# First full version of a pre-norm graph-attention layer in raw Bass: a streaming masked-matmul fast path with hand-placed semaphores, plus a general softmax branch behind a runtime flag

A Trainium2 kernel in raw Bass, reviewed for correctness before it was run.

## The reference

~~~python
import numpy as np
import jax
import jax.numpy as jnp
def _softmax(x, axis=-1):
    return jax.nn.softmax(x, axis=axis)
def _gelu(x):
    return jax.nn.gelu(x, approximate=True)
def _silu(x):
    return jax.nn.silu(x)
def _sigmoid(x):
    return jax.nn.sigmoid(x)
def _layernorm(x, axis=-1, eps=1e-5):
    m = jnp.mean(x, axis=axis, keepdims=True)
    v = jnp.var(x, axis=axis, keepdims=True)
    return (x - m) / jnp.sqrt(v + eps)
def _scatter_add(tgt, idx, src, axis=0):
    return tgt.at[idx].add(src)
def _segment_sum(src, seg, n):
    return jax.ops.segment_sum(src, seg, n)
kernel_name = 'mk_adj_preln_d1_adj_256_27b13c'
def setup_inputs(seed: int = 0):
    np.random.seed(seed)
    _w = jnp.asarray
    def _rec_inputs():
        import jax
        import jax.numpy as jnp
        _gk = jax.random.key(seed)
        x = -0.0005207 + 1.001 * jax.random.normal(jax.random.fold_in(_gk, 1), (8192, 256), jnp.float32)
        _w = (1.0 + jnp.arange(8192, dtype=jnp.float32)) ** -0.5
        _w = _w / _w.mean()
        _pij = jnp.clip(0.000488281 * _w[:, None] * _w[None, :], 0.0, 1.0)
        _a = jax.random.uniform(jax.random.fold_in(_gk, 2), (8192, 8192)) < _pij
        adj = _a.astype(jnp.int32)
        return x, adj
    x, adj = _rec_inputs()
    def _L0_gnn_setup():
        import jax, jax.numpy as jnp
        import numpy as np
        KEEP_RATIO = 0.5
        TEMP = 1.0
        NEG_BIG = -9000000000000000.0
        N_NODE = 8192
        FEA_DIM = 256
        HID_DIM = 128
        key = jax.random.key(seed)
        ks = jax.random.split(key, 7)
        features = jax.random.normal(ks[0], (N_NODE, FEA_DIM), dtype=jnp.float32)
        adj = jax.random.randint(ks[1], (N_NODE, N_NODE), 0, 2, dtype=jnp.int32)
        W1 = jax.random.normal(ks[2], (HID_DIM, FEA_DIM), dtype=jnp.float32) * 0.001
        b1 = jax.random.normal(ks[3], (HID_DIM,), dtype=jnp.float32) * 0.001
        W2 = jax.random.normal(ks[4], (HID_DIM, FEA_DIM), dtype=jnp.float32) * 0.001
        Ww = jax.random.normal(ks[5], (1, HID_DIM), dtype=jnp.float32) * 0.001
        bw = jax.random.normal(ks[6], (1,), dtype=jnp.float32) * 0.001
        return {'features': features, 'adj': adj, 'W1': W1, 'b1': b1, 'W2': W2, 'Ww': Ww, 'bw': bw}
    _L0_gnn_all = _L0_gnn_setup()
    _L0_gnn_in = {k: v for k, v in _L0_gnn_all.items() if k in ('W1', 'b1', 'W2', 'Ww', 'bw', )}
    del _L0_gnn_all
    return {
        "x": x,
        "adj": adj,
        "L0_gnn_W1": _L0_gnn_in["W1"],
        "L0_gnn_b1": _L0_gnn_in["b1"],
        "L0_gnn_W2": _L0_gnn_in["W2"],
        "L0_gnn_Ww": _L0_gnn_in["Ww"],
        "L0_gnn_bw": _L0_gnn_in["bw"],
    }
def reference(x, adj, L0_gnn_W1, L0_gnn_b1, L0_gnn_W2, L0_gnn_Ww, L0_gnn_bw):
    import jax
    import jax.numpy as jnp
    def _L0_gnn_ref(features, adj, W1, b1, W2, Ww, bw):
        import jax, jax.numpy as jnp
        import numpy as np
        KEEP_RATIO = 0.5
        TEMP = 1.0
        NEG_BIG = -9000000000000000.0
        N_NODE = 8192
        FEA_DIM = 256
        HID_DIM = 128
        s1 = features @ W1.T + b1
        s2 = features @ W2.T
        w = Ww[0]
        u = s1 @ w + bw[0]
        v = s2 @ w
        raw_att = u[:, None] + v[None, :]
        att = jnp.where(adj > 0, raw_att, NEG_BIG) * TEMP
        att = jax.nn.softmax(att, axis=1)
        prop_fea = att @ features
        adj_num = jnp.sum(adj, axis=1)
        adj_mask = (adj_num > 0).astype(features.dtype)[:, None]
        prop_fea = adj_mask * prop_fea + (1.0 - adj_mask) * features
        out = (1.0 - KEEP_RATIO) * prop_fea + KEEP_RATIO * features
        return out
    h = jnp.maximum(_layernorm(x, axis=-1), 0.0)
    x = x + _L0_gnn_ref(h, adj, L0_gnn_W1, L0_gnn_b1, L0_gnn_W2, L0_gnn_Ww, L0_gnn_bw)
    return x
_drawn_inputs = setup_inputs
def setup_inputs(seed=0):
    import zlib
    import numpy as np
    out = dict(_drawn_inputs(seed))
    spreads = {}
    factors = {}
    for name, (base, spread) in spreads.items():
        noise = np.random.default_rng([zlib.crc32(name.encode()), seed]).standard_normal(out[name].shape)
        drawn = base * np.exp(spread * noise) if base else spread * noise
        out[name] = jnp.asarray(drawn.astype(out[name].dtype))
    for name, factor in factors.items():
        out[name] = (out[name] * factor).astype(out[name].dtype)
    return out
~~~

## The kernel

A first version; none has passed the check yet.

Because the row term `u` cancels in the softmax, the fast path computes attention as a 0/1 adjacency mask times rows weighted by `exp(v - bound)`, with a ones column giving the denominator. Weighted rows are split into fp16 high and low parts and accumulated in eight PSUM banks per row chunk. Adjacency streams through four slots, and layernorm and weights are built during the first chunk. A norm test on the projected weights sends larger weights to a general per-row softmax program.

~~~python
import concourse.bass as bass
from concourse import mybir
from contextlib import ExitStack
P = 128
EPS = 1e-5
NEG_BIG = -9000000000000000.0
KEEP = 0.5
R_MAX = 2.75
LOG_SCALE = 7.624618986159398
TINY = 1e-30
BANKS = 8
PAIR = 2
SLOTS = 4
QUAD = 4
def fast_program(nc, x, adj_tiles, w2, ww, out, flag):
    f32, f16, i32 = mybir.dt.float32, mybir.dt.float16, mybir.dt.int32
    ALU, ACT = mybir.AluOpType, mybir.ActivationFunctionType
    N, F = x.shape
    HID = w2.shape[0]
    T = N // P
    CHUNKS = T // BANKS
    BLOCKS = T // (PAIR * SLOTS)
    TURNS = CHUNKS * BLOCKS
    C = F + 1
    CP = C + 1
    assert PAIR * SLOTS == 2 * QUAD == BANKS and N % (P * BANKS) == 0 and BLOCKS >= 2
    x_tiles = x.rearrange("(p t) f -> p t f", p=P)
    out_tiles = out.rearrange("(p t) f -> p t f", p=P)
    with ExitStack() as ctx:
        def sb(name, shape, dt):
            return ctx.enter_context(nc.sbuf_tensor(name, shape, dt))
        def sem(name):
            return ctx.enter_context(nc.semaphore(name))
        adj_sb = sb("adj_sb", [P, SLOTS, PAIR * BANKS * P], i32)
        mask = sb("mask", [P, SLOTS, PAIR * BANKS * P], f16)
        mask_tiles = mask[:, :, :].rearrange("p s (t k q) -> p s t k q", t=PAIR, k=BANKS)
        g_hi = sb("g_hi", [P, T, CP], f16)
        g_lo = sb("g_lo", [P, T, CP], f16)
        x_all = sb("x_all", [P, T, F], f32)
        h1 = sb("h1", [P, 2, QUAD, CP], f32)
        acc = sb("acc", [P, BANKS, CP], f32)
        h_rows = sb("h_rows", [P, BANKS, F], f32)
        w2_sb = sb("w2_sb", [HID, F], f32)
        w_col = sb("w_col", [HID, 1], f32)
        w_wide = sb("w_wide", [HID, P], f32)
        a2 = sb("a2", [P, F], f32)
        dump = sb("dump", [P, F], f32)
        norm2 = sb("norm2", [P, 1], f32)
        r_squared = sb("r_squared", [P, 1], f32)
        bound = sb("bound", [P, 1], f32)
        exp_bias = sb("exp_bias", [P, 1], f32)
        half_power = sb("half_power", [P, 1], f32)
        neg_half_power = sb("neg_half_power", [P, QUAD], f32)
        stats = sb("stats", [P, QUAD, 6], f32)
        mean_var = sb("mean_var", [P, 2, QUAD, 2], f32)
        var_eps = sb("var_eps", [P, 2, QUAD], f32)
        neg_mean = sb("neg_mean", [P, 2, QUAD], f32)
        rstd = sb("rstd", [P, T], f32)
        shift = sb("shift", [P, T], f32)
        v = sb("v", [P, 2, QUAD], f32)
        e = sb("e", [P, 2, QUAD], f32)
        floor_den = sb("floor_den", [P, BANKS], f32)
        inv_den = sb("inv_den", [P, BANKS], f32)
        prop_scale = sb("prop_scale", [P, BANKS], f32)
        empty_half = sb("empty_half", [P, BANKS], f32)
        h_scale = sb("h_scale", [P, BANKS], f32)
        h_shift = sb("h_shift", [P, BANKS], f32)
        ps = ctx.enter_context(nc.psum_tensor("ps", [P, BANKS, 512], f32))
        w_loaded = sem("w_loaded")
        x_full = [sem("x_full_even"), sem("x_full_odd")]
        adj_full = [sem(f"adj_full{i}") for i in range(SLOTS)]
        mask_ready = sem("mask_ready")
        mask_free = sem("mask_free")
        w_cleared = sem("w_cleared")
        w_wide_ready = sem("w_wide_ready")
        a2_in_psum = sem("a2_in_psum")
        a2_ready = sem("a2_ready")
        norm2_ready = sem("norm2_ready")
        r_squared_ready = sem("r_squared_ready")
        flag_ready = sem("flag_ready")
        powers_ready = sem("powers_ready")
        bound_ready = sem("bound_ready")
        exp_bias_ready = sem("exp_bias_ready")
        ones_ready = sem("ones_ready")
        bn_stats_done = sem("bn_stats_done")
        mean_var_done = sem("mean_var_done")
        var_eps_ready = sem("var_eps_ready")
        neg_mean_ready = sem("neg_mean_ready")
        rstd_ready = sem("rstd_ready")
        shift_ready = sem("shift_ready")
        h_ready = sem("h_ready")
        v_ready = sem("v_ready")
        e_ready = sem("e_ready")
        g_hi_ready = sem("g_hi_ready")
        g_ready = sem("g_ready")
        acc_done = sem("acc_done")
        bank_read = sem("bank_read")
        den_ready = sem("den_ready")
        inv_den_ready = sem("inv_den_ready")
        empty_ready = sem("empty_ready")
        prop_scale_ready = sem("prop_scale_ready")
        h_scale_ready = sem("h_scale_ready")
        h_rows_ready = sem("h_rows_ready")
        prop_added = sem("prop_added")
        out_ready = sem("out_ready")
        out_stored = sem("out_stored")
        block = ctx.enter_context(nc.Block())
        @block.sync
        def _(sp):
            def load_adjacency(turn, slot):
                n = turn * SLOTS + slot
                sp.dma_start(adj_sb[:, slot, :], adj_tiles[:, bass.ds(n, 1), :]).then_inc(adj_full[slot], 16)
            sp.dma_start(w_col[:, :], ww.rearrange("o h -> h o")).then_inc(w_loaded, 16)
            sp.dma_start(w2_sb[:, :], w2).then_inc(w_loaded, 16)
            for slot in range(SLOTS):
                load_adjacency(0, slot)
            with sp.Fori(1, TURNS) as turn:
                for slot in range(SLOTS):
                    sp.wait_ge(mask_ready, turn * SLOTS + slot - (SLOTS - 1))
                    load_adjacency(turn, slot)
        @block.gpsimd
        def _(pool):
            pool.memset(half_power[:, :], 0.5).then_inc(powers_ready, 1)
            pool.memset(neg_half_power[:, :], -0.5).then_inc(powers_ready, 1)
            pool.wait_ge(powers_ready, 2)
            pool.wait_ge(r_squared_ready, 1)
            pool.tensor_tensor(bound[:, :], r_squared[:, :], half_power[:, :], ALU.pow).then_inc(bound_ready, 1)
            pool.wait_ge(bound_ready, 1)
            pool.tensor_scalar(exp_bias[:, :], bound[:, :], -1.0, LOG_SCALE, ALU.mult, ALU.add).then_inc(exp_bias_ready, 1)
            with pool.Fori(0, BLOCKS) as blk:
                for half in range(2):
                    quad = blk * 2 + half
                    own = bass.ds(quad * QUAD, QUAD)
                    pool.wait_ge(var_eps_ready, quad + 1)
                    pool.tensor_tensor(rstd[:, own], var_eps[:, half, :], neg_half_power[:, :], ALU.pow).then_inc(rstd_ready, 1)
                    pool.wait_ge(neg_mean_ready, quad + 1)
                    pool.wait_ge(rstd_ready, quad + 1)
                    pool.tensor_tensor(shift[:, own], neg_mean[:, half, :], rstd[:, own], ALU.mult).then_inc(shift_ready, 1)
        @block.vector
        def _(dve):
            def statistics(quad, half):
                dve.wait_ge(x_full[half], (quad - half) * 8 + 16)
                for t in range(QUAD):
                    row = x_all[:, bass.ds(quad * QUAD + t, 1), :].rearrange("p o f -> p (o f)")
                    dve.bn_stats(stats[:, t, :], row).then_inc(bn_stats_done, 1)
                dve.wait_ge(bn_stats_done, quad * QUAD + QUAD)
                for t in range(QUAD):
                    dve.bn_aggr(mean_var[:, half, t, :], stats[:, t, :]).then_inc(mean_var_done, 1)
                dve.wait_ge(mean_var_done, quad * QUAD + QUAD)
                dve.tensor_scalar(var_eps[:, half, :], mean_var[:, half, :, 1], EPS, None, ALU.add).then_inc(var_eps_ready, 1)
                dve.tensor_scalar(neg_mean[:, half, :], mean_var[:, half, :, 0], -1.0, None, ALU.mult).then_inc(neg_mean_ready, 1)
            def make_mask(turn, slot):
                dve.wait_ge(adj_full[slot], turn * 16 + 16)
                dve.wait_ge(mask_free, turn * SLOTS + slot + 1)
                dve.tensor_scalar(mask[:, slot, :], adj_sb[:, slot, :], 0.0, None, ALU.is_gt)\
                   .then_inc(mask_ready, 1)
            def logits(quad, half):
                dve.wait_ge(h_ready, quad * QUAD + QUAD)
                for t in range(QUAD):
                    dve.scalar_tensor_tensor(out=dump[:, :], in0=h1[:, half, t, 0:F], scalar=1.0, in1=a2[:, :],
                                             op0=ALU.mult, op1=ALU.mult, accum_out=v[:, half, t:t + 1])\
                       .then_inc(v_ready, 1)
            def low_parts(quad, half):
                dve.wait_ge(g_hi_ready, quad * QUAD + QUAD)
                for t in range(QUAD):
                    own = bass.ds(quad * QUAD + t, 1)
                    dve.scalar_tensor_tensor(
                        out=g_lo[:, own, 0:C].rearrange("p o c -> p (o c)"), in0=h1[:, half, t, 0:C],
                        scalar=e[:, half, t:t + 1], in1=g_hi[:, own, 0:C].rearrange("p o c -> p (o c)"),
                        op0=ALU.mult, op1=ALU.subtract).then_inc(g_ready, 1)
            def first_chunk(blk, more):
                for half in range(2):
                    quad = blk * 2 + half
                    if half == 0 or more:
                        statistics(quad + 1, 1 - half)
                    logits(quad, half)
                    make_mask(blk, 2 * half)
                    low_parts(quad, half)
                    make_mask(blk, 2 * half + 1)
            def finish_rows(chunk):
                own = bass.ds(chunk * BANKS, BANKS)
                dve.wait_ge(bank_read, chunk * BANKS + 2 * BANKS)
                dve.tensor_scalar(floor_den[:, :], acc[:, :, F], TINY, None, ALU.max).then_inc(den_ready, 1)
                dve.tensor_scalar(empty_half[:, :], acc[:, :, F], 0.0, KEEP, ALU.is_le, ALU.mult).then_inc(empty_ready, 1)
                dve.wait_ge(den_ready, chunk + 1)
                dve.reciprocal(inv_den[:, :], floor_den[:, :]).then_inc(inv_den_ready, 1)
                dve.wait_ge(empty_ready, chunk + 1)
                dve.scalar_tensor_tensor(out=h_scale[:, :], in0=empty_half[:, :], scalar=KEEP, in1=rstd[:, own],
                                         op0=ALU.add, op1=ALU.mult).then_inc(h_scale_ready, 1)
                dve.scalar_tensor_tensor(out=h_shift[:, :], in0=empty_half[:, :], scalar=KEEP, in1=shift[:, own],
                                         op0=ALU.add, op1=ALU.mult).then_inc(h_scale_ready, 1)
                dve.wait_ge(inv_den_ready, chunk + 1)
                dve.tensor_scalar(prop_scale[:, :], inv_den[:, :], 1.0 - KEEP, None, ALU.mult).then_inc(prop_scale_ready, 1)
                dve.wait_ge(prop_scale_ready, chunk + 1)
                for k in range(BANKS):
                    row = x_all[:, bass.ds(chunk * BANKS + k, 1), :].rearrange("p o f -> p (o f)")
                    dve.scalar_tensor_tensor(out=acc[:, k, 0:F], in0=acc[:, k, 0:F], scalar=prop_scale[:, k:k + 1],
                                             in1=row, op0=ALU.mult, op1=ALU.add).then_inc(prop_added, 1)
                dve.wait_ge(prop_added, chunk * BANKS + BANKS)
                dve.wait_ge(h_rows_ready, chunk * BANKS + BANKS)
                dve.tensor_tensor(h_rows[:, :, :], acc[:, :, 0:F], h_rows[:, :, :], ALU.add).then_inc(out_ready, 1)
            dve.memset(w_wide[:, :], 1.0).then_inc(w_cleared, 1)
            dve.memset(h1[:, :, :, F:CP], 1.0).then_inc(ones_ready, 1)
            dve.wait_ge(w_loaded, 32)
            dve.wait_ge(w_cleared, 1)
            dve.tensor_scalar(w_wide[:, :], w_wide[:, :], w_col[:, 0:1], None, ALU.mult).then_inc(w_wide_ready, 1)
            dve.wait_ge(a2_in_psum, 1)
            dve.tensor_copy(a2[:, :], ps[:, 0, 0:F]).then_inc(a2_ready, 1)
            dve.wait_ge(a2_ready, 1)
            dve.sem_inc(bank_read, BANKS)
            dve.scalar_tensor_tensor(out=dump[:, :], in0=a2[:, :], scalar=1.0, in1=a2[:, :], op0=ALU.mult,
                                     op1=ALU.mult, accum_out=norm2[:, 0:1]).then_inc(norm2_ready, 1)
            dve.wait_ge(norm2_ready, 1)
            dve.tensor_scalar(r_squared[:, :], norm2[:, :], float(F), None, ALU.mult).then_inc(r_squared_ready, 1)
            dve.tensor_scalar(flag[0:1, 0:1], norm2[0:1, :], R_MAX * R_MAX / F, None, ALU.is_gt).then_inc(flag_ready, 1)
            statistics(0, 0)
            with dve.Fori(0, BLOCKS - 1) as blk:
                first_chunk(blk, True)
            first_chunk(BLOCKS - 1, False)
            with dve.Fori(1, CHUNKS) as chunk:
                for slot in range(SLOTS):
                    make_mask(chunk * BLOCKS, slot)
                finish_rows(chunk - 1)
                with dve.Fori(1, BLOCKS) as blk:
                    for slot in range(SLOTS):
                        make_mask(chunk * BLOCKS + blk, slot)
            finish_rows(CHUNKS - 1)
        @block.scalar
        def _(act):
            def load_x(quad, half):
                act.dma_start(x_all[:, bass.ds(quad * QUAD, QUAD), :], x_tiles[:, bass.ds(quad * QUAD, QUAD), :])\
                   .then_inc(x_full[half], 16)
            def make_g(blk, more):
                for half in range(2):
                    quad = blk * 2 + half
                    act.wait_ge(shift_ready, quad + 1)
                    if more:
                        load_x(quad + 2, half)
                    for t in range(QUAD):
                        at = quad * QUAD + t
                        row = x_all[:, bass.ds(at, 1), :].rearrange("p o f -> p (o f)")
                        nc.scalar.activation(h1[:, half, t, 0:F], row, ACT.Relu, bias=shift[:, bass.ds(at, 1)],
                                             scale=rstd[:, bass.ds(at, 1)]).then_inc(h_ready, 1)
                    act.wait_ge(exp_bias_ready, 1)
                    act.wait_ge(v_ready, quad * QUAD + QUAD)
                    nc.scalar.activation(e[:, half, :], v[:, half, :], ACT.Exp, bias=exp_bias[:, 0:1]).then_inc(e_ready, 1)
                    act.wait_ge(ones_ready, 1)
                    act.wait_ge(e_ready, quad + 1)
                    act.wait_ge(h_ready, quad * QUAD + QUAD)
                    for t in range(QUAD):
                        own = bass.ds(quad * QUAD + t, 1)
                        nc.scalar.activation(g_hi[:, own, 0:C].rearrange("p o c -> p (o c)"), h1[:, half, t, 0:C],
                                             ACT.Copy, scale=e[:, half, t:t + 1]).then_inc(g_hi_ready, 1)
            load_x(0, 0)
            load_x(1, 1)
            with act.Fori(0, BLOCKS - 1) as blk:
                make_g(blk, True)
            make_g(BLOCKS - 1, False)
            with act.Fori(0, CHUNKS) as chunk:
                for k in range(BANKS):
                    if k < BANKS - 1:
                        act.wait_ge(acc_done, chunk * (BANKS - 1) + k + 1)
                    else:
                        act.wait_ge(mask_free, (chunk + 1) * (BLOCKS * SLOTS) + SLOTS)
                    nc.scalar.activation(acc[:, k, 0:C], ps[:, k, 0:C], ACT.Copy).then_inc(bank_read, 1)
                act.wait_ge(h_scale_ready, chunk * 2 + 2)
                act.wait_ge(out_stored, chunk * 16)
                for k in range(BANKS):
                    row = x_all[:, bass.ds(chunk * BANKS + k, 1), :].rearrange("p o f -> p (o f)")
                    nc.scalar.activation(h_rows[:, k, :], row, ACT.Relu, bias=h_shift[:, k:k + 1],
                                         scale=h_scale[:, k:k + 1]).then_inc(h_rows_ready, 1)
                act.wait_ge(out_ready, chunk + 1)
                act.dma_start(out_tiles[:, bass.ds(chunk * BANKS, BANKS), :], h_rows[:, :, :]).then_inc(out_stored, 16)
            act.wait_ge(out_stored, CHUNKS * 16)
            act.wait_ge(flag_ready, 1)
        @block.tensor
        def _(pe):
            def product(chunk, blk, first, last):
                for slot in range(SLOTS):
                    pe.wait_ge(mask_ready, (chunk * BLOCKS + blk) * SLOTS + slot + 1)
                    pe.wait_ge(g_ready, (blk * SLOTS + slot + 1) * PAIR)
                    for k in range(BANKS):
                        if first and slot == 0:
                            pe.wait_ge(bank_read, chunk * BANKS + k + 1)
                        for t in range(PAIR):
                            tile = bass.ds(blk * (SLOTS * PAIR) + slot * PAIR + t, 1)
                            begins = first and slot == 0 and t == 0
                            ends = last and slot == SLOTS - 1 and t == PAIR - 1
                            nc.tensor.matmul(ps[:, k, 0:C], mask_tiles[:, slot, t, k, :],
                                             g_hi[:, tile, 0:C].rearrange("p o c -> p (o c)"), start=begins, stop=False)
                            done = nc.tensor.matmul(ps[:, k, 0:C], mask_tiles[:, slot, t, k, :],
                                                    g_lo[:, tile, 0:C].rearrange("p o c -> p (o c)"), start=False, stop=ends)
                            if k == BANKS - 1 and t == PAIR - 1:
                                done.then_inc(mask_free, 1)
                            elif ends:
                                done.then_inc(acc_done, 1)
            pe.sem_inc(mask_free, SLOTS)
            pe.wait_ge(w_wide_ready, 1)
            nc.tensor.matmul(ps[:, 0, 0:F], w_wide[:, :], w2_sb[:, :], start=True, stop=True).then_inc(a2_in_psum, 1)
            with pe.Fori(0, CHUNKS) as chunk:
                product(chunk, 0, True, False)
                if BLOCKS > 2:
                    with pe.Fori(1, BLOCKS - 1) as blk:
                        product(chunk, blk, False, False)
                product(chunk, BLOCKS - 1, False, True)
def general_program(nc, x, adj, w1, b1, w2, ww, bw, v_row, out):
    f32, i32 = mybir.dt.float32, mybir.dt.int32
    ALU, ACT, AX = mybir.AluOpType, mybir.ActivationFunctionType, mybir.AxisListType
    N, F = x.shape
    HID = w2.shape[0]
    B = N // P
    x_tiles = x.rearrange("(b p) f -> p b f", p=P)
    out_tiles = out.rearrange("(b p) f -> p b f", p=P)
    adj_tiles = adj.rearrange("(b p) n -> p b n", p=P)
    with ExitStack() as ctx:
        def sb(name, shape, dt):
            return ctx.enter_context(nc.sbuf_tensor(name, shape, dt))
        def pb(name, shape):
            return ctx.enter_context(nc.psum_tensor(name, shape, f32))
        def sem(name):
            return ctx.enter_context(nc.semaphore(name))
        h_all = sb("gen_h_all", [P, B, F], f32)
        v_wide = sb("gen_v_wide", [P, N], f32)
        att = sb("gen_att", [P, N], f32)
        adj_row = sb("gen_adj_row", [P, N], i32)
        x_tile = sb("gen_x_tile", [P, F], f32)
        prop = sb("gen_prop", [P, F], f32)
        block_in = sb("gen_block_in", [P, P], f32)
        block_t = sb("gen_block_t", [P, P], f32)
        identity = sb("gen_identity", [P, P], f32)
        w_wide = sb("gen_w_wide", [HID, P], f32)
        w1_sb = sb("gen_w1", [HID, F], f32)
        w2_sb = sb("gen_w2", [HID, F], f32)
        w_col = sb("gen_w_col", [HID, 1], f32)
        b1_col = sb("gen_b1_col", [HID, 1], f32)
        bw_col = sb("gen_bw_col", [P, 1], f32)
        a1 = sb("gen_a1", [P, F], f32)
        a2 = sb("gen_a2", [P, F], f32)
        u_const = sb("gen_u_const", [P, 1], f32)
        dump = sb("gen_dump", [P, F], f32)
        big = sb("gen_big", [P, 1], f32)
        power = sb("gen_power", [P, 1], f32)
        stats = sb("gen_stats", [P, 6], f32)
        mean_var = sb("gen_mean_var", [P, 2], f32)
        rstd = sb("gen_rstd", [P, 1], f32)
        u_all = sb("gen_u_all", [P, B], f32)
        v_all = sb("gen_v_all", [P, B], f32)
        count = sb("gen_count", [P, 1], f32)
        neg_max = sb("gen_neg_max", [P, 1], f32)
        total = sb("gen_total", [P, 1], f32)
        has = sb("gen_has", [P, 1], f32)
        prop_scale = sb("gen_prop_scale", [P, 1], f32)
        h_scale = sb("gen_h_scale", [P, 1], f32)
        ps_a1, ps_a2, ps_c = pb("gen_ps_a1", [P, F]), pb("gen_ps_a2", [P, F]), pb("gen_ps_c", [P, 1])
        ps_t, ps_o = pb("gen_ps_t", [P, P]), pb("gen_ps_o", [P, F])
        loaded = sem("gen_loaded")
        dve_setup = sem("gen_dve_setup")
        w_wide_ready = sem("gen_w_wide_ready")
        weights_in_psum = sem("gen_weights_in_psum")
        identity_ready = sem("gen_identity_ready")
        identity_cleared = sem("gen_identity_cleared")
        power_ready = sem("gen_power_ready")
        dve_norm = sem("gen_dve_norm")
        var_ready = sem("gen_var_ready")
        rstd_ready = sem("gen_rstd_ready")
        v_ready = sem("gen_v_ready")
        v_stored = sem("gen_v_stored")
        v_wide_loaded = sem("gen_v_wide_loaded")
        adj_loaded = sem("gen_adj_loaded")
        x_loaded = sem("gen_x_loaded")
        dve_rows = sem("gen_dve_rows")
        logits_ready = sem("gen_logits_ready")
        exp_ready = sem("gen_exp_ready")
        block_ready = sem("gen_block_ready")
        block_turned = sem("gen_block_turned")
        block_t_ready = sem("gen_block_t_ready")
        block_done = sem("gen_block_done")
        out_ready = sem("gen_out_ready")
        out_stored = sem("gen_out_stored")
        block = ctx.enter_context(nc.Block())
        @block.sync
        def _(sp):
            sp.dma_start(w_col[:, :], ww.rearrange("o h -> h o")).then_inc(loaded, 16)
            sp.dma_start(b1_col[:, :], b1).then_inc(loaded, 16)
            sp.dma_start(bw_col[:, :], bw.to_broadcast([P, 1])).then_inc(loaded, 16)
            sp.dma_start(w1_sb[:, :], w1).then_inc(loaded, 16)
            sp.dma_start(w2_sb[:, :], w2).then_inc(loaded, 16)
            sp.dma_start(h_all[:, :, :], x_tiles).then_inc(loaded, 16)
            sp.wait_ge(v_ready, B)
            sp.dma_start(v_row.rearrange("o (b p) -> p (o b)", p=P), v_all[:, :],
                         allow_slow_non_contiguous=True).then_inc(v_stored, 16)
            sp.wait_ge(v_stored, 16)
            sp.dma_start(v_wide[:, :], v_row.to_broadcast([P, N])).then_inc(v_wide_loaded, 16)
            with sp.Fori(0, B) as b:
                sp.wait_ge(out_stored, b * 16)
                sp.dma_start(adj_row[:, :], adj_tiles[:, bass.ds(b, 1), :]).then_inc(adj_loaded, 16)
                sp.dma_start(x_tile[:, :], x_tiles[:, bass.ds(b, 1), :]).then_inc(x_loaded, 16)
                sp.wait_ge(out_ready, b + 1)
                sp.dma_start(out_tiles[:, bass.ds(b, 1), :], x_tile[:, :]).then_inc(out_stored, 16)
            sp.wait_ge(out_stored, B * 16)
        @block.gpsimd
        def _(pool):
            pool.memset(identity[:, :], 0.0).then_inc(identity_cleared, 1)
            pool.wait_ge(identity_cleared, 1)
            pool.affine_select(out=identity[:, :], in_=identity[:, :], compare_op=ALU.not_equal, fill=1.0,
                               base=0, pattern=[[-1, P]], channel_multiplier=1).then_inc(identity_ready, 1)
            pool.memset(power[:, :], -0.5).then_inc(power_ready, 1)
            pool.wait_ge(power_ready, 1)
            with pool.Fori(0, B) as b:
                pool.wait_ge(var_ready, b + 1)
                pool.tensor_tensor(rstd[:, :], mean_var[:, 1:2], power[:, :], ALU.pow).then_inc(rstd_ready, 1)
        @block.vector
        def _(dve):
            dve.memset(w_wide[:, :], 1.0).then_inc(dve_setup, 1)
            dve.memset(big[:, :], NEG_BIG).then_inc(dve_setup, 1)
            dve.wait_ge(loaded, 96)
            dve.wait_ge(dve_setup, 2)
            dve.tensor_scalar(w_wide[:, :], w_wide[:, :], w_col[:, 0:1], None, ALU.mult).then_inc(w_wide_ready, 1)
            dve.wait_ge(weights_in_psum, 3)
            dve.tensor_copy(a1[:, :], ps_a1[:, :]).then_inc(dve_setup, 1)
            dve.tensor_copy(a2[:, :], ps_a2[:, :]).then_inc(dve_setup, 1)
            dve.tensor_tensor(u_const[:, :], ps_c[:, :], bw_col[:, :], ALU.add).then_inc(dve_setup, 1)
            dve.wait_ge(dve_setup, 5)
            STEPS = 8
            with dve.Fori(0, B) as b:
                row = h_all[:, bass.ds(b, 1), :].rearrange("p o f -> p (o f)")
                dve.bn_stats(stats[:, :], row).then_inc(dve_norm, 1)
                dve.wait_ge(dve_norm, b * STEPS + 1)
                dve.bn_aggr(mean_var[:, :], stats[:, :]).then_inc(dve_norm, 1)
                dve.wait_ge(dve_norm, b * STEPS + 2)
                dve.tensor_scalar(mean_var[:, 1:2], mean_var[:, 1:2], EPS, None, ALU.add).then_inc(var_ready, 1)
                dve.wait_ge(rstd_ready, b + 1)
                dve.tensor_scalar(row, row, mean_var[:, 0:1], rstd[:, 0:1], ALU.subtract, ALU.mult).then_inc(dve_norm, 1)
                dve.wait_ge(dve_norm, b * STEPS + 3)
                dve.tensor_scalar(row, row, 0.0, None, ALU.max).then_inc(dve_norm, 1)
                dve.wait_ge(dve_norm, b * STEPS + 4)
                dve.scalar_tensor_tensor(out=dump[:, :], in0=row, scalar=1.0, in1=a1[:, :], op0=ALU.mult,
                                         op1=ALU.mult, accum_out=u_all[:, bass.ds(b, 1)]).then_inc(dve_norm, 1)
                dve.wait_ge(dve_norm, b * STEPS + 5)
                dve.tensor_tensor(u_all[:, bass.ds(b, 1)], u_all[:, bass.ds(b, 1)], u_const[:, :], ALU.add)\
                   .then_inc(dve_norm, 1)
                dve.scalar_tensor_tensor(out=dump[:, :], in0=row, scalar=1.0, in1=a2[:, :], op0=ALU.mult,
                                         op1=ALU.mult, accum_out=v_all[:, bass.ds(b, 1)]).then_inc(v_ready, 1)
                dve.wait_ge(v_ready, b + 1)
                dve.sem_inc(dve_norm, 2)
            dve.wait_ge(v_wide_loaded, 16)
            ROW_STEPS = 9
            with dve.Fori(0, B) as b:
                def step(n):
                    dve.wait_ge(dve_rows, b * ROW_STEPS + n)
                dve.wait_ge(adj_loaded, b * 16 + 16)
                dve.wait_ge(x_loaded, b * 16 + 16)
                dve.tensor_reduce(count[:, :], adj_row[:, :], AX.X, ALU.add).then_inc(dve_rows, 1)
                dve.tensor_scalar(att[:, :], v_wide[:, :], u_all[:, bass.ds(b, 1)], None, ALU.add).then_inc(dve_rows, 1)
                step(2)
                dve.tensor_scalar(adj_row[:, :], adj_row[:, :], 0.0, None, ALU.is_le).then_inc(dve_rows, 1)
                step(3)
                dve.copy_predicated(att[:, :], adj_row[:, :], big[:, 0:1].to_broadcast([P, N])).then_inc(dve_rows, 1)
                step(4)
                dve.tensor_reduce(neg_max[:, :], att[:, :], AX.X, ALU.max, negate=True).then_inc(logits_ready, 1)
                dve.wait_ge(exp_ready, b + 1)
                with dve.Fori(0, B) as j:
                    n = b * B + j
                    dve.tensor_copy(block_in[:, :], att[:, bass.ds(j * P, P)]).then_inc(block_ready, 1)
                    dve.wait_ge(block_turned, n + 1)
                    dve.tensor_copy(block_t[:, :], ps_t[:, :]).then_inc(block_t_ready, 1)
                    dve.wait_ge(block_done, n + 1)
                dve.reciprocal(prop_scale[:, :], total[:, :]).then_inc(dve_rows, 1)
                dve.tensor_scalar(has[:, :], count[:, :], 0.0, 1.0 - KEEP, ALU.is_gt, ALU.mult).then_inc(dve_rows, 1)
                step(6)
                dve.tensor_scalar(h_scale[:, :], has[:, :], -1.0, 1.0, ALU.mult, ALU.add).then_inc(dve_rows, 1)
                dve.tensor_tensor(prop_scale[:, :], prop_scale[:, :], has[:, :], ALU.mult).then_inc(dve_rows, 1)
                step(8)
                row = h_all[:, bass.ds(b, 1), :].rearrange("p o f -> p (o f)")
                dve.scalar_tensor_tensor(out=prop[:, :], in0=row, scalar=h_scale[:, 0:1], in1=x_tile[:, :],
                                         op0=ALU.mult, op1=ALU.add).then_inc(dve_rows, 1)
                step(9)
                dve.scalar_tensor_tensor(out=x_tile[:, :], in0=ps_o[:, :], scalar=prop_scale[:, 0:1], in1=prop[:, :],
                                         op0=ALU.mult, op1=ALU.add).then_inc(out_ready, 1)
                dve.wait_ge(out_ready, b + 1)
        @block.scalar
        def _(act):
            with act.Fori(0, B) as b:
                act.wait_ge(logits_ready, b + 1)
                nc.scalar.activation(att[:, :], att[:, :], ACT.Exp, bias=neg_max[:, 0:1],
                                     accum_out=total[:, 0:1]).then_inc(exp_ready, 1)
        @block.tensor
        def _(pe):
            pe.wait_ge(w_wide_ready, 1)
            nc.tensor.matmul(ps_a1[:, :], w_wide[:, :], w1_sb[:, :], start=True, stop=True).then_inc(weights_in_psum, 1)
            nc.tensor.matmul(ps_a2[:, :], w_wide[:, :], w2_sb[:, :], start=True, stop=True).then_inc(weights_in_psum, 1)
            nc.tensor.matmul(ps_c[:, :], w_wide[:, :], b1_col[:, :], start=True, stop=True).then_inc(weights_in_psum, 1)
            pe.wait_ge(identity_ready, 1)
            with pe.Fori(0, B) as b:
                def column_block(j, first, last):
                    n = b * B + j
                    pe.wait_ge(block_ready, n + 1)
                    nc.tensor.transpose(ps_t[:, :], block_in[:, :], identity[:, :]).then_inc(block_turned, 1)
                    pe.wait_ge(block_t_ready, n + 1)
                    nc.tensor.matmul(ps_o[:, :], block_t[:, :], h_all[:, bass.ds(j, 1), :].rearrange("p o f -> p (o f)"),
                                     start=first, stop=last).then_inc(block_done, 1)
                column_block(0, True, False)
                with pe.Fori(1, B - 1) as j:
                    column_block(j, False, False)
                column_block(B - 1, False, True)
def kernel(x, adj, L0_gnn_W1, L0_gnn_b1, L0_gnn_W2, L0_gnn_Ww, L0_gnn_bw):
    import numpy as np
    import concourse.bacc as bacc
    from concourse.bass_utils import run_bass_kernel_spmd
    x, adj = np.asarray(x), np.asarray(adj)
    N, F = x.shape
    T = N // P
    tiled = adj.reshape(P, T // BANKS, BANKS, P, T // PAIR, PAIR).transpose(3, 1, 4, 5, 2, 0)
    tiled = np.ascontiguousarray(tiled.transpose(1, 2, 0, 3, 4, 5)).reshape(-1, P, PAIR * BANKS * P)
    arrays = {
        "x": x, "adj": adj, "adj_tiled": tiled,
        "w1": np.asarray(L0_gnn_W1), "b1": np.asarray(L0_gnn_b1).reshape(-1, 1), "w2": np.asarray(L0_gnn_W2),
        "ww": np.asarray(L0_gnn_Ww), "bw": np.asarray(L0_gnn_bw).reshape(1, 1),
    }
    nc = bacc.Bacc("TRN2", target_bir_lowering=False, num_devices=1)
    ins = {n: nc.dram_tensor(f"in_{n}", a.shape, mybir.dt.from_np(a.dtype), kind="ExternalInput").ap()
           for n, a in arrays.items()}
    out = nc.dram_tensor("out", (N, F), mybir.dt.float32, kind="ExternalOutput").ap()
    v_row = nc.dram_tensor("v_row", (1, N), mybir.dt.float32, kind="Internal").ap()
    with nc.sbuf_tensor("flag", [1, 1], mybir.dt.int32) as flag:
        fast_program(nc, ins["x"], ins["adj_tiled"].rearrange("n p c -> p n c"), ins["w2"], ins["ww"], out, flag)
        beyond = nc.values_load(flag[0:1, 0:1], min_val=0, max_val=1)
        with nc.If(beyond > 0):
            general_program(nc, ins["x"], ins["adj"], ins["w1"], ins["b1"], ins["w2"], ins["ww"], ins["bw"], v_row, out)
        nc.end_all_ifs()
    r = run_bass_kernel_spmd(nc, [{f"in_{n}": a for n, a in arrays.items()}], core_ids=[0])
    return r.results[0]["out"]
~~~

## The check

The check is the build for the chip, then a run in the instruction-level simulator with its race detector on. The run must end, and the outputs must be finite and agree with the reference within bounds. The ways it can end:

A. it passes
B. a data race: two accesses to the same memory (SBUF, PSUM or DRAM) that nothing orders, a PSUM bank conflict among them
C. a semaphore race: a wait that different increments can meet, or an increment or clear that is not ordered with a wait and can change what the wait sees
D. deadlock or hang: instructions wait on each other for ever, whether the build finds the cycle, the simulator stops, or the run times out
E. NaN or inf turns up in an output or on the way
F. wrong values: finite, but they differ from the reference by more than the check allows
G. a read of memory that was never written or still holds another tile's data, or an access out of bounds
H. the build refuses the kernel: no space, an operand or instruction that the hardware rules do not allow, or a check of the builder such as low-precision accumulation
I. the chip stops the program with an error

## The review, before the run

Sizes: T=64, CHUNKS=8, BLOCKS=8, TURNS=64, C=257, CP=258.

**Layout.** The host transposes give `n = chunk*32 + pair`. The kernel uses `n = turn*SLOTS + slot`, and its tile is `blk*8 + slot*2 + t`. These agree, and `"(p t) f -> p t f"` numbers rows the same way. The mask is [source, destination], as lhsT requires.

**Adjacency and mask slots.** The reload of n waits `turn * SLOTS + slot - (SLOTS - 1)`, so mask n-4 is done. `make_mask` waits for `mask_free` of n+1. Four come from `pe.sem_inc(mask_free, SLOTS)`, then one per slot, so PE group n-4 is done. Each `adj_full[slot]` has one DMA in flight.

**PSUM.** Each `ps[:, k, :]` is one 2 KiB bank. `start=begins` occurs once per bank per chunk, and g_lo accumulates. `acc_done` rises 7 per chunk; bank 7 uses `(chunk + 1) * (BLOCKS * SLOTS) + SLOTS`, exactly 4+32(c+1). The a2 copy is protected by `dve.sem_inc(bank_read, BANKS)` after `a2_ready`. PE at chunk c+1 needs 8(c+1)+k+1, the count after ACT reads bank k. ACT cannot increment `bank_read` before the DVE increment, because PE needs all eight first. PE and ACT never share a bank at once.

**x loads.** Each parity has one load in flight. `(quad - half) * 8 + 16` gives 16, 32, and so on. ACT reads x through the chain x_full, bn_stats, var_eps, shift_ready.

**Double-buffered h1, v, e, var_eps and neg_mean.** ACT rewrites `h1[half]` for quad+2 only after `shift_ready`. That follows DVE `statistics(quad+2)`, issued after `low_parts(quad)`. This relies on DVE finishing in order; the Trainium skill's PSUM page says the VectorE queue is strict FIFO. `v` is protected by `g_hi_ready`; `var_eps` and `neg_mean` by `h_ready`. `stats` is protected by `mean_var_done`.

**Same-engine read after write.** The Trainium skill's VectorE page warns that such reads need a semaphore. Each step of `finish_rows` has one (`den_ready`, `empty_ready`, `inv_den_ready`, `prop_scale_ready`, `prop_added`). Pool waits `rstd_ready`, and ACT waits `e_ready` and `h_ready`.

**Dump.** `logits` writes `dump` four times in a row with no wait. Nothing reads it, so this is write-after-write on one in-order engine. A strict race detector could object.

**Output.** `acc` is rewritten only after `out_ready`. `h_rows` is rewritten only after `out_stored >= chunk*16`. `h_scale` is protected by `h_rows_ready`.

**Progress.** `make_mask(blk, 2*half)` precedes `low_parts(quad)`, but needs only PE group n-4, whose tiles belong to quad-2. `make_mask(chunk*BLOCKS, slot)` before `finish_rows(chunk-1)` needs only the previous chunk's last groups. No cycle was found.

**Space.** The large buffers take 32768+16384+2×33024+65536+2×8256+8192 bytes. Weights and small tensors add about 4.8 KB, for roughly 210.3 KB. The SBUF page of the Trainium skill leaves about 208 KiB (212992 bytes), so it fits with under 3 KB spare. The general program allocates after these are released and needs about 174 KB.

**Uninitialised reads.** h1 columns F:CP are set to one. Column 257 of g and acc is never read.

**Numerics.** e ≤ exp(7.6246)=2048 and h ≤ 16, so g ≤ 32768, inside fp16. The low part restores the residual. Empty rows give acc=0 times a finite 5e29, with h coefficient 0.5+0.5. norm2 is about 3e-8 against a 0.0295 threshold, so the flag is 0 and the general branch is built but not run.

**Least trust: builder acceptance.** `g_hi[:, own, 0:C].rearrange("p o c -> p (o c)")` merges a size-one dim of stride 258 with 257 elements, which needs special treatment of unit dims. `bias=shift[:, bass.ds(at, 1)]` needs register-held scalar pointers. `ww.rearrange("o h -> h o")` lacks the non-contiguous allowance used for `v_row`. The adjacency DMA pairs [P,2048] with [P,1,2048]. Each looks like an accepted idiom, but no line shown proves it.

Chances: A 58, B 11, C 4, D 3, E 1, F 4, G 2, H 16, I 1.

Forecast: A.

## The result

The version failed with a data race.

~~~text
RaceCondition: Single-core race (core 0)
WRITE(dump) without proper synchronization with prior op WRITE(dump) which is DVE instruction #28, but this WRITE is only synchronized with DVE instructions through #25.
Prior Instruction I-244 : DVE TensorScalarPtr wait:S[h_ready]>=R[DVE_tmp_241] out=[dt.float32@dump_set:[[256, 128], [1, 256]], dt.float32@v_set:[[8, 128], [1, 1]]] in=[dt.float32@h1_set:[[2064, 128], [1, 256]], 1, dt.float32@a2_set:[[256, 128], [1, 256]]] op0=AluOpType.mult reverse0=False op1=AluOpType.mult reverse1=False apply_transpose=False is_tensor_scalar_addr=False is_scalar_tensor_tensor=True is_tensor_tensor_scan=False negate_second_output=False  update:S[v_ready]++1
Current Instruction I-245 : DVE TensorScalarPtr out=[dt.float32@dump_set:[[256, 128], [1, 256]], dt.float32@v_set+1:[[8, 128], [1, 1]]] in=[dt.float32@h1_set+258:[[2064, 128], [1, 256]], 1, dt.float32@a2_set:[[256, 128], [1, 256]]] op0=AluOpType.mult reverse0=False op1=AluOpType.mult reverse1=False apply_transpose=False is_tensor_scalar_addr=False is_scalar_tensor_tensor=True is_tensor_tensor_scan=False negate_second_output=False  update:S[v_ready]++1
~~~

## The repair

A later version passed the same check. Against the failing version:

~~~diff
--- before.py
+++ after.py
@@ -44,7 +44,6 @@
         w_col = sb("w_col", [HID, 1], f32)
         w_wide = sb("w_wide", [HID, P], f32)
         a2 = sb("a2", [P, F], f32)
-        dump = sb("dump", [P, F], f32)
         norm2 = sb("norm2", [P, 1], f32)
         r_squared = sb("r_squared", [P, 1], f32)
         bound = sb("bound", [P, 1], f32)
@@ -144,6 +143,7 @@
                     row = x_all[:, bass.ds(quad * QUAD + t, 1), :].rearrange("p o f -> p (o f)")
                     dve.bn_stats(stats[:, t, :], row).then_inc(bn_stats_done, 1)
                 dve.wait_ge(bn_stats_done, quad * QUAD + QUAD)
+                dve.wait_ge(ones_ready, 1)
                 for t in range(QUAD):
                     dve.bn_aggr(mean_var[:, half, t, :], stats[:, t, :]).then_inc(mean_var_done, 1)
                 dve.wait_ge(mean_var_done, quad * QUAD + QUAD)
@@ -157,7 +157,7 @@
             def logits(quad, half):
                 dve.wait_ge(h_ready, quad * QUAD + QUAD)
                 for t in range(QUAD):
-                    dve.scalar_tensor_tensor(out=dump[:, :], in0=h1[:, half, t, 0:F], scalar=1.0, in1=a2[:, :],
+                    dve.scalar_tensor_tensor(out=h_rows[:, half * QUAD + t, :], in0=h1[:, half, t, 0:F], scalar=1.0, in1=a2[:, :],
                                              op0=ALU.mult, op1=ALU.mult, accum_out=v[:, half, t:t + 1])\
                        .then_inc(v_ready, 1)
             def low_parts(quad, half):
@@ -208,7 +208,7 @@
             dve.tensor_copy(a2[:, :], ps[:, 0, 0:F]).then_inc(a2_ready, 1)
             dve.wait_ge(a2_ready, 1)
             dve.sem_inc(bank_read, BANKS)
-            dve.scalar_tensor_tensor(out=dump[:, :], in0=a2[:, :], scalar=1.0, in1=a2[:, :], op0=ALU.mult,
+            dve.scalar_tensor_tensor(out=acc[:, 0, 0:F], in0=a2[:, :], scalar=1.0, in1=a2[:, :], op0=ALU.mult,
                                      op1=ALU.mult, accum_out=norm2[:, 0:1]).then_inc(norm2_ready, 1)
             dve.wait_ge(norm2_ready, 1)
             dve.tensor_scalar(r_squared[:, :], norm2[:, :], float(F), None, ALU.mult).then_inc(r_squared_ready, 1)
@@ -426,6 +426,7 @@
                 row = h_all[:, bass.ds(b, 1), :].rearrange("p o f -> p (o f)")
                 dve.bn_stats(stats[:, :], row).then_inc(dve_norm, 1)
                 dve.wait_ge(dve_norm, b * STEPS + 1)
+                dve.wait_ge(w_wide_ready, 1)
                 dve.bn_aggr(mean_var[:, :], stats[:, :]).then_inc(dve_norm, 1)
                 dve.wait_ge(dve_norm, b * STEPS + 2)
                 dve.tensor_scalar(mean_var[:, 1:2], mean_var[:, 1:2], EPS, None, ALU.add).then_inc(var_ready, 1)
@@ -455,10 +456,12 @@
                 step(2)
                 dve.tensor_scalar(adj_row[:, :], adj_row[:, :], 0.0, None, ALU.is_le).then_inc(dve_rows, 1)
                 step(3)
+                dve.wait_ge(w_wide_ready, 1)
                 dve.copy_predicated(att[:, :], adj_row[:, :], big[:, 0:1].to_broadcast([P, N])).then_inc(dve_rows, 1)
                 step(4)
                 dve.tensor_reduce(neg_max[:, :], att[:, :], AX.X, ALU.max, negate=True).then_inc(logits_ready, 1)
                 dve.wait_ge(exp_ready, b + 1)
+                dve.wait_ge(w_wide_ready, 1)
                 with dve.Fori(0, B) as j:
                     n = b * B + j
                     dve.tensor_copy(block_in[:, :], att[:, bass.ds(j * P, P)]).then_inc(block_ready, 1)
~~~

## Which parts matter

Each of these was run through the same check:

- only the part of the repair at lines 147 to 147 (from `for t in range(QUAD):`) of the failing version: failed with a data race, as before
- only the part of the repair at lines 160 to 160 (from `dve.scalar_tensor_tensor(out=dump[:, :], in0=h1[:, half, t, 0:F], scal`) of the failing version: passed the check
- only the part of the repair at lines 211 to 211 (from `dve.scalar_tensor_tensor(out=dump[:, :], in0=a2[:, :], scalar=1.0, in1`) of the failing version: failed with a data race, as before
- only the part of the repair at lines 429 to 429 (from `dve.bn_aggr(mean_var[:, :], stats[:, :]).then_inc(dve_norm, 1)`) of the failing version: failed with a data race, as before
- only the part of the repair at lines 458 to 462 (from `dve.copy_predicated(att[:, :], adj_row[:, :], big[:, 0:1].to_broadcast`) of the failing version: failed with a data race, as before

## Why

**The fault.** `logits` issues four instructions in a row with one shared destination:

`for t in range(QUAD):`
`dve.scalar_tensor_tensor(out=dump[:, :], in0=h1[:, half, t, 0:F], scalar=1.0, in1=a2[:, :],`

Each writes the whole of `dump` and puts its wanted result in its own column, `accum_out=v[:, half, t:t + 1]`. The only wait, `dve.wait_ge(h_ready, quad * QUAD + QUAD)`, stands before the loop. Each instruction increments `v_ready`, but in the fast program DVE never waits on `v_ready`, so no wait orders one of the four writes of `dump` before the next.

**How the message comes about.** Count DVE instructions from one, leaving out waits and `sem_inc`.
- #1 to #7 are the two memsets, the `w_wide` product, the `a2` copy, the `norm2` product, `r_squared` and `flag`.
- `statistics(0, 0)` is #8 to #17: four `bn_stats`, four `bn_aggr`, `var_eps`, `neg_mean`.
- On the first trip `first_chunk` calls `statistics(1, 1)`, which is #18 to #27, with `bn_aggr` at #22 to #25.
- `logits(0, 0)` then begins at #28 with t=0.

The tool's prior write is #28, with output `v_set`. The current write has output `v_set+1`, so it is t=1.

The last DVE instruction that DVE itself has waited for is #25, through `dve.wait_ge(mean_var_done, quad * QUAD + QUAD)` with quad=1, which is 8. The wait on `h_ready` reaches back through ACT and Pool only to quad 0's `var_eps` and `neg_mean`, #16 and #17. Hence "only synchronized with DVE instructions through #25".

The neighbouring loops escape because each t (or k) has its own slice: `stats[:, t, :]`, `mean_var[:, half, t, :]`, one `g_lo` tile, `acc[:, k, 0:F]`. Between quads `dump` is ordered: `low_parts` waits on `g_hi_ready`, and ACT gets there only after `act.wait_ge(v_ready, quad * QUAD + QUAD)`.

**What removes it.** The part at line 160 alone passed. It writes `h_rows[:, half * QUAD + t, :]`, so the four products go to four rows and the two halves together use eight. A row comes round again two quads later, ordered by the same `v_ready`, `e_ready`, `g_hi_ready` chain. ACT puts real data in `h_rows` only after `act.wait_ge(h_scale_ready, chunk * 2 + 2)`, behind all of `logits`. This removes the unordered overlap itself rather than hiding it, although the bytes concerned were never read.

**What has nothing to do with it.** The parts at lines 147, 211, 429 and 458 to 462 each failed alone with a data race, and none is needed beside line 160. The `norm2` write to `dump` at line 211 was already closed by `dve.wait_ge(norm2_ready, 1)`. Lines 429 and 458 to 462 lie in the general program. Deleting the `dump` buffer only becomes possible once both its users have moved.

**Not settled.** Nothing shows why the extra waits on `ones_ready` and `w_wide_ready` were added. A wait on `v_ready` between the four instructions should also satisfy the check, at the cost of serialising them (not run).

## On a chip

Probably only the checker objects: every use of `dump` by an instruction of the fast program is an `out=`, so whichever of two writes lands last, no result changes, and the four `v` columns are distinct. This rests on the code; the PSUM page that the review cites adds that the VectorE queue is strict FIFO, while the VectorE page it cites warns that the drain between operations is no data-visibility fence, which would matter if `dump` were read. No chip run is shown.

## The review in hindsight

The review found the exact place and then forecast A, with B at 11. The step that fell short is: "Nothing reads it, so this is write-after-write on one in-order engine. A strict race detector could object." Both sentences are true, but the review gave the objection little weight and did not settle what the detector counts as ordering.

The check was stated to run with the race detector on. The code also treats DVE as needing semaphores against itself throughout: `finish_rows` waits on its own `den_ready`, `inv_den_ready` and `prop_added`. The general program even separates its two writes of its own `dump` with `dve.wait_ge(dve_norm, b * STEPS + 5)`. In the fast program `logits` was the one DVE loop whose writes had neither a wait between them nor separate slices.

The review's other use of in-order completion, for `h1`, held: there another engine waits on a later DVE instruction's increment. With line 160 alone changed, the check accepted that. The difference between the two cases was visible in the code: between the four writes in `logits` DVE waits for no increment. The place named as deserving least trust, builder acceptance, was not the fault: the run with line 160 alone passed with all four forms it lists unchanged.

## What to carry to other kernels

In hand-synchronised code, list every destination written by consecutive instructions of one engine other than TensorE, scratch outputs beside `accum_out` included, and ask for either a wait or an explicit drain between the writes or separate bytes. This check reported a same-engine write-after-write on a buffer that nothing reads. In-order issue alone did not count as ordering, while a wait on a later DVE instruction's increment was accepted as covering earlier DVE ones; that does not carry over to DMAs in general, whose completions need not be in order of issue. Giving each instruction of an unrolled group its own slice clears the overlap within the group without adding a wait; reuse of the slices by a later group must still be ordered.
